# A change to a kernel

A Trainium2 kernel in Tile for eight cores. Each change is traced through the code before it is run; then its result is given, and at the end why.

## The inputs

From the reference program:

~~~python
kernel_name = 'mk_adaln_d1_jaxref_r8_4a8789'
_drawn_inputs = setup_float32
def setup_float32(seed: int=0):
    np.random.seed(seed)
    _w = jnp.asarray
    def _L0_attn_setup():
        import jax, jax.numpy as jnp
        import numpy as np
        N_HEAD = 16
        key = jax.random.key(0)
        k1, k2, k3 = jax.random.split(key, 3)
        B, T, C = (4, 256, 256)
        x = jax.random.normal(k1, (B, T, C), dtype=jnp.float32)
        w_attn = jax.random.normal(k2, (C, 3 * C), dtype=jnp.float32) * (1.0 / np.sqrt(C))
        b_attn = jnp.zeros((3 * C,), dtype=jnp.float32)
        w_proj = jax.random.normal(k3, (C, C), dtype=jnp.float32) * (1.0 / np.sqrt(C))
        b_proj = jnp.zeros((C,), dtype=jnp.float32)
        return {'x': x, 'w_attn': w_attn, 'b_attn': b_attn, 'w_proj': w_proj, 'b_proj': b_proj}
    _L0_attn_in = _L0_attn_setup()
    def _L0_ffn_setup():
        import jax, jax.numpy as jnp
        import numpy as np
        GROUP_SIZE = 64
        def ternary_quant(w_fp32, g=GROUP_SIZE):
            w = w_fp32.astype(jnp.bfloat16)
            w_g = w.reshape(-1, g)
            scale = jnp.clip(jnp.mean(jnp.abs(w_g), axis=-1, keepdims=True), 1e-08, None)
            q = jnp.clip(jnp.round(w_g / scale), -1, 1)
            w_hat = (q * scale).reshape(w.shape)
            return w + jax.lax.stop_gradient(w_hat - w)
        def rms_norm(x):
            eps = jnp.finfo(x.dtype).eps.astype(jnp.float32)
            xf = x.astype(jnp.float32)
            inv = jax.lax.rsqrt(jnp.mean(xf * xf, axis=-1, keepdims=True) + eps)
            return (xf * inv).astype(x.dtype)
        key = jax.random.key(0)
        k1, k2, k3 = jax.random.split(key, 3)
        B, S, D = (2, 256, 256)
        H = 4 * D
        x = jax.random.normal(k1, (B, S, D), dtype=jnp.float32).astype(jnp.bfloat16)
        w_gate_up = jax.random.normal(k2, (2 * H, D), dtype=jnp.float32) * 0.02
        w_proj = jax.random.normal(k3, (D, H), dtype=jnp.float32) * 0.02
        return {'x': x, 'w_gate_up': w_gate_up, 'w_proj': w_proj}
    _L0_ffn_in = _L0_ffn_setup()
    _L0_c = _w((lambda *s: np.random.randn(*s).astype(np.float32) * 0.05)(4, 256))
    _L0_wmod = _w((lambda *s: np.random.randn(*s).astype(np.float32) * 0.05)(256, 6 * 256) * 256 ** (-0.5))
    _d = {'L0_attn_x': _L0_attn_in['x'], 'L0_attn_w_attn': _L0_attn_in['w_attn'], 'L0_attn_b_attn': _L0_attn_in['b_attn'], 'L0_attn_w_proj': _L0_attn_in['w_proj'], 'L0_attn_b_proj': _L0_attn_in['b_proj'], 'L0_ffn_w_gate_up': _L0_ffn_in['w_gate_up'], 'L0_ffn_w_proj': _L0_ffn_in['w_proj'], 'L0_c': _L0_c, 'L0_wmod': _L0_wmod}
    _x0 = _d['L0_attn_x']
    _d['L0_attn_x'] = jax.random.normal(jax.random.fold_in(jax.random.key(0), 1), (4, 256, 256), dtype=_x0.dtype)
    del _x0
    return _d
def setup_float32(seed=0):
    import zlib
    import numpy as np
    out = dict(_drawn_inputs(seed))
    spreads = {'L0_attn_b_attn': (0.0, 0.293), 'L0_attn_b_proj': (0.0, 0.303)}
    factors = {}
    for name, (base, spread) in spreads.items():
        noise = np.random.default_rng([zlib.crc32(name.encode()), seed]).standard_normal(out[name].shape)
        drawn = base * np.exp(spread * noise) if base else spread * noise
        out[name] = jnp.asarray(drawn.astype(out[name].dtype))
    for name, factor in factors.items():
        out[name] = (out[name] * factor).astype(out[name].dtype)
    return out
def setup_inputs():
    return {k: jnp.asarray(v).astype(jnp.bfloat16) for k, v in setup_float32(0).items()}
~~~

## The kernel

This version passes the check below.

~~~python
from contextlib import ExitStack
import numpy as np
import concourse.bass as bass
from concourse import mybir
BF = mybir.dt.bfloat16
F32 = mybir.dt.float32
ACT = mybir.ActivationFunctionType
ALU = mybir.AluOpType
AX = mybir.AxisListType
ET = mybir.EngineType
NEG = -1.0e30
MAGIC = 12582912.0
def input_shard_spec():
    b = ("core_a", "core_b")
    r = ("core_a", "core_b", "hbm")
    return {
        "L0_attn_x": (b, None, None),
        "L0_c": (b, None),
        "L0_ffn_w_gate_up": (r, None),
        "L0_ffn_w_proj": (None, r),
    }
def _consts():
    import ml_dtypes
    c = np.zeros((2, 128, 384), np.float32)
    k = np.arange(128)
    for h in range(2):
        tok = 2 * np.arange(64) + h
        m = np.where(k[None, :] <= tok[:, None], 0.0, NEG)
        c[h, :, 128:256] = np.concatenate([m, m])
        c[h, :, 256:384] = np.concatenate([m, m])
    return c.astype(ml_dtypes.bfloat16)
def kernel(tc, ins, outs):
    nc = tc.nc
    V, S, G, T, SP = nc.vector, nc.scalar, nc.gpsimd, nc.tensor, nc.sync
    cdram = nc.inline_tensor(_consts(), name="kconst")
    groups = [list(range(8))]
    with (
        tc.sbuf_pool(name="sb", bufs=1) as sb,
        tc.psum_pool(name="ps", bufs=1) as ps,
        ExitStack() as stack,
        tc.manual_schedule(engines={ET.PE, ET.Activation, ET.DVE, ET.Pool, ET.SP}),
    ):
        def bank(name, tag, shape=(128, 512), dt=F32):
            return ps.tile(list(shape), dt, name=name, tag=tag, bufs={"s1": 4, "s2": 3, "y": 1}[tag])
        LNEXP = "natural_log_exp_and_others"
        S.preload_act_table_set(LNEXP)
        xt = sb.tile([128, 2, 256], BF, name="xt")
        SP.dma_start(out=xt[:], in_=ins["L0_attn_x"][0].rearrange("(t p) n -> p t n", p=128))
        ct = sb.tile([128, 2], BF, name="ct")
        wmod = sb.tile([128, 2, 1536], BF, name="wmod")
        wm = ins["L0_wmod"].rearrange("(p k) n -> p k n", k=2)
        S.dma_start(out=ct[:], in_=ins["L0_c"][0, :].rearrange("(p k) -> p k", k=2))
        S.dma_start(out=wmod[:, :, 0:512], in_=wm[:, :, 0:512])
        wa = sb.tile([128, 2, 768], BF, name="wa")
        wf = sb.tile([128, 768], BF, name="wf")
        SP.dma_start(
            out=wf[:, 0:512].rearrange("p (k n) -> p k n", k=2),
            in_=ins["L0_ffn_w_gate_up"].rearrange("(k p) n -> p k n", p=128),
        )
        SP.dma_start(out=wa[:], in_=ins["L0_attn_w_attn"].rearrange("(k p) n -> p k n", p=128))
        ph = T.snap(T.partition_id() % 2)
        h = SP.snap(SP.partition_id() % 2)
        ones = sb.tile([128, 128], BF, name="ones")
        V.memset(ones[:], 1.0)
        bz = sb.tile([128, 128], BF, name="bz")
        V.memset(bz[:], 0.0)
        S.dma_start(out=bz[0:6, :], in_=ins["L0_attn_b_attn"].rearrange("(a n) -> a n", a=6))
        S.dma_start(out=bz[6:8, :], in_=ins["L0_attn_b_proj"].rearrange("(a n) -> a n", a=2))
        SP.dma_start(
            out=wf[:, 512:768].rearrange("p (k n) -> p k n", k=2),
            in_=ins["L0_ffn_w_proj"].rearrange("(k p) n -> p k n", p=128),
        )
        cd = cdram[bass.ds(h, 1), :, :].rearrange("a p f -> p (a f)")
        kTx = [sb.tile([128, 2, 3, 128], BF, name="kTx%d" % p) for p in range(2)]
        for p in range(2):
            o = slice(64 - 64 * p, 128 - 64 * p)
            SP.dma_start(out=kTx[p][o].rearrange("p j t k -> p j (t k)"), in_=cd[o, :].unsqueeze(1).to_broadcast([64, 2, 384]))
        SP.dma_start(out=wmod[:, :, 512:1536], in_=wm[:, :, 512:1536])
        xo = sb.tile([128, 256], BF, name="xo")
        SP.dma_start(out=xo[:], in_=ins["L0_attn_x"][0].rearrange("(q h) n -> h q n", h=2)[bass.ds(h, 1)].rearrange("a q n -> q (a n)"))
        wp = sb.tile([128, 2, 256], BF, name="wp")
        SP.dma_start(out=wp[:], in_=ins["L0_attn_w_proj"].rearrange("(k p) n -> p k n", p=128))
        vaug = sb.tile([128, 2, 16, 17], BF, name="vaug")
        V.memset(vaug[:], 1.0)
        eps1 = sb.tile([128, 1], F32, name="eps1")
        V.memset(eps1[:], 1e-5)
        eps2 = sb.tile([128, 1], F32, name="eps2")
        V.memset(eps2[:], float(np.finfo(np.float32).eps))
        ident = sb.tile([128, 128], BF, name="ident")
        G.memset(ident[:], 1.0)
        G.affine_select(out=ident[:], in_=ident[:], pattern=[[1, 128]], base=0, channel_multiplier=-1,
                        compare_op=ALU.is_equal, fill=0.0)
        hmx = [sb.tile([128, 4, 64], BF, name="hmx%d" % p) for p in range(2)]
        cc_ = sb.tile([128, 2], F32, name="cc_")
        sg_ = sb.tile([128, 3, 2], F32, name="sg_")
        for p in range(2):
            if p:
                G.tensor_scalar(out=cc_[:], in0=ct[:], scalar1=-80.0, scalar2=None, op0=ALU.max)
            a, o = slice(64 * p, 64 * p + 64), slice(64 - 64 * p, 128 - 64 * p)
            G.memset(hmx[p][:], 1.0)
            G.affine_select(out=hmx[p][a], in_=hmx[p][a], pattern=[[-16, 4], [0, 64]], base=0, channel_multiplier=1,
                            compare_op=ALU.is_ge, fill=0.0)
            G.affine_select(out=hmx[p][a], in_=hmx[p][a], pattern=[[16, 4], [0, 64]], base=15, channel_multiplier=-1,
                            compare_op=ALU.is_ge, fill=0.0)
            G.affine_select(out=hmx[p][o], in_=hmx[p][o], pattern=[[0, 4], [1, 64]], base=0, channel_multiplier=-1,
                            compare_op=ALU.is_equal, fill=0.0)
        qTx = [sb.tile([128, 2, 2, 64], BF, name="qTx%d" % p) for p in range(2)]
        for p in range(2):
            V.memset(qTx[p][:], 1.0)
        pT = sb.tile([128, 4, 4, 2, 2, 64], BF, name="pT")
        G.memset(pT[:, :, :, 1, 0, :], 0.0)
        wmine = sb.tile([128, 768], BF, name="wmine")
        wall = sb.tile([128, 8, 512], BF, name="wall")
        wlp = sb.tile([128, 8, 256], BF, name="wlp")
        mcol = sb.tile([128, 1], BF, name="mcol")
        V.memset(mcol[:], 1.0 / 1024)
        cc = stack.enter_context(tc.collective(replica_groups=groups, shared_outs=[wall[:], wlp[:]], sems=2))
        warm = bank("warm", "y")
        def fill(n, w=128, bk=None):
            for _ in range(n):
                T.matmul((bk or warm)[:, 0:w], lhsT=ones[:], rhs=ones[:].unsqueeze(1).to_broadcast([128, w // 128, 128]), start=True, stop=True)
        fill(6, 512)
        w3 = wf[:].rearrange("p (g n) -> p g n", n=64)
        asum = sb.tile([128, 12], F32, name="asum")
        scl = sb.tile([128, 12], BF, name="scl")
        rcp = sb.tile([128, 12], F32, name="rcp")
        u_ = sb.tile([128, 12, 64], BF, name="u_")
        qt = sb.tile([128, 12, 64], BF, name="qt")
        wq = sb.tile([128, 768], BF, name="wq")
        def quant_a(g0_, g1_):
            V.tensor_reduce(out=asum[:, g0_:g1_], in_=w3[:, g0_:g1_], axis=AX.X, op=ALU.add, apply_absolute_value=True)
        def quant_s(a, b):
            G.tensor_scalar(out=scl[:, a:b], in0=asum[:, a:b], scalar1=1.0 / 64, scalar2=1e-8, op0=ALU.mult, op1=ALU.max)
            G.tensor_scalar(out=rcp[:, a:b], in0=scl[:, a:b], scalar1=1.0 + 2.0 ** -20, scalar2=None, op0=ALU.mult)
        def quant_u(a, b):
            G.tensor_tensor(out=u_[:, a:b], in0=w3[:, a:b], in1=rcp[:, a:b].unsqueeze(2).to_broadcast([128, b - a, 64]), op=ALU.mult)
        def quant_b1(a, b):
            V.tensor_scalar(out=u_[:, a:b], in0=u_[:, a:b], scalar1=1.0, scalar2=-1.0, op0=ALU.min, op1=ALU.max)
        def quant_b2(a, b):
            V.tensor_scalar(out=qt[:, a:b], in0=u_[:, a:b], scalar1=MAGIC, scalar2=-MAGIC, op0=ALU.add, op1=ALU.add)
        def quant_c(a, b):
            G.tensor_tensor(out=wq[:, a * 64:b * 64].rearrange("p (g n) -> p g n", n=64), in0=qt[:, a:b],
                            in1=scl[:, a:b].unsqueeze(2).to_broadcast([128, b - a, 64]), op=ALU.mult)
        hn = sb.tile([128, 2, 256], BF, name="hn")
        st = sb.tile([128, 2, 6], F32, name="st")
        mv = sb.tile([128, 2, 2], F32, name="mv")
        lv = sb.tile([128, 2], F32, name="lv")
        rs = sb.tile([128, 2], F32, name="rs")
        sc = sb.tile([128, 2], BF, name="sc")
        V.bn_stats(out=st[:, 0, :], in_=xt[:, 0, :])
        V.bn_stats(out=st[:, 1, :], in_=xt[:, 1, :])
        for t in range(2):
            V.bn_aggr(out=mv[:, t, :], in_=st[:, t, :])
        S.activation(out=sg_[:, 0], in_=cc_[:], func=ACT.Exp, scale=-1.0)
        S.activation(out=sg_[:, 1], in_=sg_[:, 0], func=ACT.Ln, bias=1.0)
        S.activation(out=sg_[:, 2], in_=sg_[:, 1], func=ACT.Exp, scale=-1.0)
        S.activation(out=lv[:], in_=mv[:, :, 1], func=ACT.Ln, bias=eps1[:])
        S.activation(out=rs[:], in_=lv[:], func=ACT.Exp, scale=-0.5)
        V.tensor_tensor(out=sc[:], in0=sg_[:, 2], in1=ct[:], op=ALU.mult)
        quant_a(0, 4)
        for t in range(2):
            V.tensor_scalar(out=hn[:, t, :], in0=xt[:, t, :], scalar1=mv[:, t, 0:1], scalar2=rs[:, t:t + 1],
                            op0=ALU.subtract, op1=ALU.mult)
        quant_a(4, 8)
        def modcols(mps, which, col):
            for cb in range(2):
                for k in range(2):
                    o = which * 256 + cb * 128
                    T.matmul(mps[:, col + cb:col + cb + 1], lhsT=wmod[:, k, o:o + 128], rhs=sc[:, k:k + 1],
                             start=(k == 0), stop=(k == 1))
        mc = sb.tile([128, 12], F32, name="mc")
        mps = bank("mps", "s2", (128, 4))
        hT = sb.tile([128, 2, 256], BF, name="hT")
        tps = [bank("tp%d" % cb, "s2", (128, 256)) for cb in range(2)]
        bps = bank("bps", "s1", (128, 8))
        def tpmm(t):
            for cb in range(2):
                T.matmul(tps[cb][:, t * 128:(t + 1) * 128], lhsT=hn[:, t, cb * 128:(cb + 1) * 128], rhs=ident[:],
                         start=(t == 0), stop=(t == 1))
        modcols(mps, 0, 0)
        modcols(mps, 1, 2)
        S.copy(out=mc[:, 0:2], in_=mps[:, 0:2])
        S.activation(out=mc[:, 2:4], in_=mps[:, 2:4], func=ACT.Identity, bias=1.0)
        tpmm(0)
        tpmm(1)
        T.matmul(bps[:], lhsT=bz[:], rhs=ident[:, 0:8], start=True, stop=True)
        V.tensor_scalar(out=hT[:, 0, :], in0=tps[0][:], scalar1=mc[:, 2:3], scalar2=mc[:, 0:1], op0=ALU.mult, op1=ALU.add)
        S.activation(out=hT[:, 1, :], in_=tps[1][:], func=ACT.Identity, scale=mc[:, 3:4], bias=mc[:, 1:2])
        V.tensor_copy(out=mc[:, 4:12], in_=bps[:])
        quant_a(8, 12)
        quant_s(0, 12)
        bvc = sb.tile([128, 2], BF, name="bvc")
        G.tensor_copy(out=bvc[:], in_=mc[:, 8:10])
        qe = [sb.tile([128, 2, 2, 4, 64], BF, name="qe%d" % p) for p in range(2)]
        def qmm(out, J):
            for cb in range(2):
                T.matmul(out, lhsT=wa[:, cb, J * 128:(J + 1) * 128], rhs=hT[:, cb, bass.ds(ph, 128, 2)], start=(cb == 0), stop=(cb == 1))
        def kmm(out, J):
            for cb in range(2):
                T.matmul(out, lhsT=wa[:, cb, 256 + J * 128:256 + (J + 1) * 128], rhs=hT[:, cb, :], start=(cb == 0), stop=(cb == 1))
        def evac_q(u, src, e):
            J, p = u // 2, u % 2
            r = slice(64 * p, 64 * p + 64)
            out, in_, b = qTx[p][r, J].rearrange("p c q -> p (c q)"), src[r], mc[r, 4 + J:5 + J]
            if e is S:
                S.activation(out=out, in_=in_, func=ACT.Identity, bias=b)
            else:
                e.tensor_scalar(out=out, in0=in_, scalar1=b, scalar2=None, op0=ALU.add)
        def evac_k(u, src):
            J, p = u // 2, u % 2
            r = slice(64 * p, 64 * p + 64)
            S.activation(out=kTx[p][r, J, 0:2].rearrange("p t k -> p (t k)"), in_=src[r], func=ACT.Identity, bias=mc[r, 6 + J:7 + J])
            G.tensor_copy(out=kTx[p][r, J, 2], in_=kTx[p][r, J, 0])
        def expand(u, c0, c1, e):
            J, p, n = u // 2, u % 2, c1 - c0
            e.tensor_tensor(out=qe[p][:, J, c0:c1], in0=qTx[p][:, J, c0:c1].unsqueeze(2).to_broadcast([128, n, 4, 64]),
                            in1=hmx[p][:].unsqueeze(1).to_broadcast([128, n, 4, 64]), op=ALU.mult)
        qp0 = bank("qp0", "s1", (128, 128))
        kp0 = bank("kp0", "s1", (128, 256))
        qmm(qp0[:], 0)
        kmm(kp0[:], 0)
        qk1 = bank("qk1", "y", (128, 384))
        qmm(qk1[:, 0:128], 1)
        kmm(qk1[:, 128:384], 1)
        evac_q(0, qp0[:], V)
        evac_k(0, kp0[:])
        evac_q(1, qp0[:], S)
        expand(0, 1, 2, V)
        expand(0, 0, 1, V)
        V.reciprocal(out=rcp[:], in_=rcp[:])
        quant_u(0, 8)
        evac_k(1, kp0[:])
        expand(1, 0, 2, V)
        evac_q(2, qk1[:, 0:128], S)
        evac_k(2, qk1[:, 128:384])
        quant_u(8, 12)
        vp = bank("vp", "s2", (128, 2, 256))
        def vmm(t):
            for cb in range(2):
                T.matmul(vp[:, t, :], lhsT=hT[:, cb, t * 128:(t + 1) * 128], rhs=wa[:, cb, 512:768], start=(cb == 0), stop=(cb == 1))
        vmm(0)
        vmm(1)
        nm = sb.tile([128, 4, 2, 2], BF, name="nm")
        def pass1(u, between=None):
            J, par = u // 2, u % 2
            hi = bank("hi%d" % u, "s1", (128, 2, 256))
            for p in range(2):
                T.matmul(hi[:, p, :], lhsT=qe[par][:, J, 1, 2 * p:2 * p + 2, :].rearrange("p a b -> p (a b)"),
                         rhs=kTx[par][:, J, 0:2, :].rearrange("p t k -> p (t k)"), start=(p == 0), stop=(p == 1))
            if between:
                between()
            lo = bank("lo%d" % u, "s1", (128, 2, 128))
            for p in range(2):
                T.matmul(lo[:, p, :], lhsT=qe[par][:, J, 0, 2 * p:2 * p + 2, :].rearrange("p a b -> p (a b)"),
                         rhs=kTx[par][:, J, 2, :], start=(p == 0), stop=(p == 1))
            def reduce(c):
                with nc.allow_low_precision(reason="row max rounded to bf16, used alike in numerator and denominator"):
                    V.tensor_reduce(out=nm[:, u, c, :], in_=(hi if c else lo)[:], axis=AX.X, op=ALU.max, negate=True)
            return reduce
        def pass2(u, between=None):
            J, par = u // 2, u % 2
            b1 = bank("b1%d" % u, "s2", (128, 4, 64))
            T.matmul(b1[:], lhsT=kTx[par][:, J, 1, :], rhs=qe[par][:, J, 1], start=True, stop=False)
            if between:
                between()
            b0 = bank("b0%d" % u, "s2", (128, 2, 4, 64))
            T.matmul(b0[:, 1], lhsT=kTx[par][:, J, 0, :], rhs=qe[par][:, J, 1], start=True, stop=False)
            T.matmul(b0[:, 0], lhsT=kTx[par][:, J, 2, :], rhs=qe[par][:, J, 0], start=False, stop=False)
            def shift(out, c, p, stop):
                T.matmul(out[:, 2 * p:2 * p + 2, :], lhsT=nm[:, u, c, p:p + 1].to_broadcast([128, 128]), rhs=ident[:],
                         start=False, stop=stop)
            def finish():
                for p in range(2):
                    shift(b1, 1, p, p == 1)
                S.activation(out=pT[:, u, :, 1, 1, :], in_=b1[:], func=ACT.Exp, scale=0.25)
                for p in range(2):
                    shift(b0[:, 1], 1, p, False)
                for p in range(2):
                    shift(b0[:, 0], 0, p, p == 1)
                S.activation(out=pT[:, u, :, 0].rearrange("k i c q -> k c i q"), in_=b0[:], func=ACT.Exp, scale=0.25)
            return finish
        def pv(u, yp):
            for i in range(4):
                hd = 4 * u + i
                for t in range(2):
                    T.matmul(yp[:, hd % 8, :], lhsT=pT[:, u, i, t].rearrange("k c q -> k (c q)"), rhs=vaug[:, t, hd, :],
                             start=(t == 0), stop=(t == 1))
        def quant_t0():
            wtp = bank("wtp0", "s1", (128, 512), BF)
            for rb in range(2):
                for db in range(2):
                    T.transpose(wtp[:, db * 256 + rb * 128:db * 256 + (rb + 1) * 128],
                                wq[:, rb * 256 + db * 128:rb * 256 + (db + 1) * 128], ident[:])
            state["wtp0"] = wtp
        def quant_t1():
            wtp = bank("wtp1", "s1", (128, 256), BF)
            for cb in range(2):
                T.transpose(wtp[:, cb * 128:(cb + 1) * 128], wq[:, 512 + cb * 128:512 + (cb + 1) * 128], ident[:])
            S.copy(out=wmine[:, 512:768], in_=wtp[:])
        def gather_w(i):
            dst, src, sem = ((wall, wmine[:, 0:512], cc.sems[0]), (wlp, wmine[:, 512:768], cc.sems[1]))[i]
            inc = cc.remote_dma_broadcast_einops(dst[:], src, remote_sem=sem, repeat="R p f -> S p R f")
            cc.wait_inc(sem, inc, acquire=[dst[:]])
            if i:
                stack.close()
        mc2 = sb.tile([128, 10], F32, name="mc2")
        ccb = sb.tile([128, 2], BF, name="ccb")
        gm = sb.tile([128, 4], F32, name="gm")
        gs = sb.tile([128, 4], F32, name="gs")
        gc = sb.tile([128, 4], BF, name="gc")
        bpg = sb.tile([128, 2], BF, name="bpg")
        grow = sb.tile([128, 512], BF, name="grow")
        wpg = sb.tile([128, 2, 256], BF, name="wpg")
        state = {}
        def gates_alloc():
            state["mps2"] = bank("mps2", "s2", (128, 10))
        def gates_a():
            mps2 = state["mps2"]
            modcols(mps2, 3, 0)
            modcols(mps2, 4, 2)
            modcols(mps2, 2, 4)
            modcols(mps2, 5, 6)
            for cb in range(2):
                for k in range(2):
                    T.matmul(mps2[:, 8 + cb:9 + cb], lhsT=wp[:, k, cb * 128:(cb + 1) * 128], rhs=bvc[:, k:k + 1],
                             start=(k == 0), stop=(k == 1))
        def gates_m():
            mps2 = state["mps2"]
            S.copy(out=mc2[:], in_=mps2[:])
            S.activation(out=ccb[:], in_=mps2[:, 2:4], func=ACT.Identity, bias=1.0)
        def gates_b():
            g = mc2[:, 4:8]
            G.tensor_scalar(out=gs[:], in0=g, scalar1=0.0, scalar2=0.5, op0=ALU.is_ge, op1=ALU.subtract)
            G.tensor_tensor(out=gm[:], in0=g, in1=gs[:], op=ALU.mult)
            G.tensor_scalar(out=gm[:], in0=gm[:], scalar1=0.125, scalar2=4.0, op0=ALU.max, op1=ALU.mult)
            G.tensor_tensor(out=gc[:], in0=gm[:], in1=gs[:], op=ALU.mult)
        def gates_c(g):
            if g == 0:
                state["gps"] = bank("gps", "s1")
            gps = state["gps"]
            for i in (2 * g, 2 * g + 1):
                T.matmul(gps[:, i * 128:(i + 1) * 128], lhsT=gc[:, i:i + 1].to_broadcast([128, 128]), rhs=ident[:],
                         start=True, stop=True)
        def gates_d(g):
            o, i = grow[:, g * 256:g * 256 + 256], state["gps"][:, g * 256:g * 256 + 256]
            if g == 0:
                V.tensor_copy(out=o, in_=i)
            else:
                S.copy(out=o, in_=i)
            if g == 0:
                for cb in range(2):
                    G.tensor_tensor(out=wpg[:, cb, :], in0=wp[:, cb, :], in1=grow[:, 0:256], op=ALU.mult)
        red = pass1(0)
        red(1)
        red(0)
        evac_q(3, qk1[:, 0:128], S)
        evac_k(3, qk1[:, 128:384])
        S.copy(out=vaug[:, :, :, 0:16], in_=vp[:].rearrange("p t (h d) -> p t h d", d=16))
        red = pass1(1, lambda: pass2(0)())
        expand(2, 0, 2, V)
        red(1)
        quant_b1(0, 8)
        red(0)
        quant_b2(0, 8)
        quant_c(0, 8)
        expand(3, 0, 2, V)
        red = pass1(2)
        gates_alloc()
        gates_a()
        quant_b1(8, 12)
        quant_b2(8, 12)
        red(1)
        red(0)
        gates_m()
        gates_b()
        quant_c(8, 12)
        G.tensor_tensor(out=mc[:, 10:12], in0=mc[:, 10:12], in1=mc2[:, 8:10], op=ALU.add)
        G.tensor_tensor(out=bpg[:], in0=mc[:, 10:12], in1=gc[:, 0:2], op=ALU.mult)
        pass2(1)()
        dsb = sb.tile([128, 2, 128], BF, name="dsb")
        def dsb_mm(cb):
            G.tensor_scalar(out=dsb[:, cb, :], in0=ident[:], scalar1=mc2[:, cb:cb + 1], scalar2=None, op0=ALU.mult)
        ypa = bank("ypa", "y", (128, 8, 17))
        red = pass1(3)
        red(1)
        pv(0, ypa)
        red(0)
        pass2(2)()
        yn = sb.tile([128, 256], BF, name="yn")
        yT = sb.tile([128, 2, 128], BF, name="yT")
        rc = sb.tile([128, 2, 8], F32, name="rc")
        def recip(half, yp):
            V.reciprocal(out=rc[:, half, :], in_=yp[:, :, 16])
        def norm(half, yp):
            V.tensor_tensor(out=yn[:, half * 128:(half + 1) * 128].rearrange("p (h d) -> p h d", d=16), in0=yp[:, :, 0:16],
                            in1=rc[:, half, :].unsqueeze(2).to_broadcast([128, 8, 16]), op=ALU.mult)
        fin = pass2(3, quant_t0)
        V.tensor_copy(out=wmine[:, 0:512], in_=state["wtp0"][:])
        gather_w(0)
        dsb_mm(0)
        fin()
        gates_c(0)
        gates_d(0)
        pv(1, ypa)
        recip(0, ypa)
        norm(0, ypa)
        quant_t1()
        gather_w(1)
        dsb_mm(1)
        ytp = [None, None]
        def ytrans(half):
            ytp[half] = bank("ytp%d" % half, "s2", (128, 128), BF)
            T.transpose(ytp[half][:], yn[:, half * 128:(half + 1) * 128], ident[:])
        def ycopy(half):
            V.tensor_copy(out=yT[:, half], in_=ytp[half][:])
        ypb = bank("ypb", "s1", (128, 8, 17))
        pv(2, ypb)
        pv(3, ypb)
        ytrans(0)
        recip(1, ypb)
        norm(1, ypb)
        S.copy(out=yT[:, 0], in_=ytp[0][:])
        zp = bank("zp", "s1", (128, 256))
        T.matmul(zp[:], lhsT=ident[:], rhs=xo[:], start=True, stop=False)
        for cb in range(2):
            T.matmul(zp[:, cb * 128:(cb + 1) * 128], lhsT=bpg[:, cb:cb + 1].to_broadcast([128, 128]), rhs=ident[:], start=False, stop=False)
        ytrans(1)
        ycopy(1)
        T.matmul(zp[:], lhsT=yT[:, 0, :], rhs=wpg[:, 0, :], start=False, stop=False)
        junk = bank("junk", "y")
        T.matmul(zp[:], lhsT=yT[:, 1, :], rhs=wpg[:, 1, :], start=False, stop=True)
        gates_c(1)
        gates_d(1)
        cbp = bank("cbp", "s2", (128, 256))
        for cb in range(2):
            T.matmul(cbp[:, cb * 128:(cb + 1) * 128], lhsT=ccb[:, cb:cb + 1].to_broadcast([128, 128]), rhs=ident[:], start=True, stop=True)
        cbrow = sb.tile([128, 256], BF, name="cbrow")
        S.copy(out=cbrow[:], in_=cbp[:])
        x1 = zp
        st2 = sb.tile([128, 6], F32, name="st2")
        mv2 = sb.tile([128, 2], F32, name="mv2")
        lv2 = sb.tile([128, 1], F32, name="lv2")
        rs2 = sb.tile([128, 1], F32, name="rs2")
        V.bn_stats(out=st2[:], in_=x1[:])
        V.bn_aggr(out=mv2[:], in_=st2[:])
        S.activation(out=lv2[:], in_=mv2[:, 1:2], func=ACT.Ln, bias=eps1[:])
        S.activation(out=rs2[:], in_=lv2[:], func=ACT.Exp, scale=-0.5)
        S.preload_act_table(ACT.Silu)
        h2 = sb.tile([128, 256], BF, name="h2")
        dg = sb.tile([128, 128], BF, name="dg")
        h2T = sb.tile([128, 2, 128], BF, name="h2T")
        tp2 = [bank("tp2%d" % cb, "s2", (128, 128)) for cb in range(2)]
        for cb in range(2):
            T.matmul(tp2[cb][:], lhsT=dsb[:, cb, :], rhs=ones[:], start=True, stop=False)
        fill(16, bk=junk)
        V.scalar_tensor_tensor(out=h2[:], in0=x1[:], scalar=mv2[:, 0:1], in1=cbrow[:], op0=ALU.subtract, op1=ALU.mult)
        x1s = sb.tile([128, 256], F32, name="x1s")
        S.copy(out=x1s[:], in_=x1[:])
        V.tensor_scalar(out=dg[:], in0=ident[:], scalar1=rs2[:], scalar2=None, op0=ALU.mult)
        for cb in range(2):
            T.matmul(tp2[cb][:], lhsT=h2[:, cb * 128:(cb + 1) * 128], rhs=dg[:], start=False, stop=True)
        for cb in range(2):
            V.tensor_copy(out=h2T[:, cb, :], in_=tp2[cb][:])
        fill(4, bk=junk)
        wg = wall[:]
        def wcol(db, hid):
            r, o = hid // 256, hid % 256
            return wg[:, r, db * 256 + o:db * 256 + o + 128]
        fT = sb.tile([128, 8, 128], BF, name="fT")
        sg = sb.tile([128, 8, 128], BF, name="sg")
        sq = sb.tile([128, 8, 128], BF, name="sq")
        def square(j0, j1, e):
            e.tensor_tensor(out=sq[:, j0:j1, :], in0=fT[:, j0:j1, :], in1=fT[:, j0:j1, :], op=ALU.mult)
        gps_ = [bank("gp%d" % i, "s2", (128, 2, 128)) for i in range(3)]
        gps_.append(None)
        ups_ = [None] * 4
        def gmm(ci, ten, base):
            for db in range(2):
                for j in range(2):
                    T.matmul(ten[:, j, :], lhsT=wcol(db, base + (2 * ci + j) * 128), rhs=h2T[:, db, :],
                             start=(db == 0 and j == 0), stop=(db == 1 and j == 1))
        def gate_act(ci):
            S.activation(out=sg[:, 2 * ci:2 * ci + 2, :], in_=gps_[ci][:], func=ACT.Silu)
        def upp_mul(ci):
            V.tensor_tensor(out=fT[:, 2 * ci:2 * ci + 2, :], in0=ups_[ci][:], in1=sg[:, 2 * ci:2 * ci + 2, :], op=ALU.mult)
        def gate(ci):
            if gps_[ci] is None:
                gps_[ci] = bank("gp%d" % ci, "s2", (128, 2, 128))
            gmm(ci, gps_[ci], 0)
            gate_act(ci)
        def upp(ci):
            ups_[ci] = bank("up%d" % ci, "s1", (128, 2, 128))
            gmm(ci, ups_[ci], 1024)
            upp_mul(ci)
        ups_[0] = bank("up0", "s1", (128, 2, 128))
        for db in range(2):
            for ten, base in ((gps_[0], 0), (ups_[0], 1024)):
                for j in range(2):
                    T.matmul(ten[:, j, :], lhsT=wcol(db, base + j * 128), rhs=h2T[:, db, :],
                             start=(db == 0 and j == 0), stop=(db == 1 and j == 1))
        gate_act(0)
        upp_mul(0)
        square(0, 2, V)
        gate(1)
        upp(1)
        square(2, 4, G)
        gate(2)
        gate(3)
        S.preload_act_table_set(LNEXP)
        upp(2)
        square(4, 5, G)
        upp(3)
        ssp = bank("ssp", "s2", (128, 1))
        fp = bank("fp", "s1", (128, 256))
        def ssm(js):
            for j in js:
                T.matmul(ssp[:], lhsT=sq[:, j, :], rhs=mcol[:], start=(j == 0), stop=(j == 7))
        def fpm(js):
            for j in js:
                T.matmul(fp[:], lhsT=fT[:, j, :], rhs=wlp[:, j, :], start=(j == 0), stop=(j == 7))
        square(5, 8, V)
        fpm(range(0, 8))
        ssm(range(0, 8))
        li = sb.tile([128, 1], F32, name="li")
        ri = sb.tile([128, 1], F32, name="ri")
        S.activation(out=li[:], in_=ssp[:], func=ACT.Ln, bias=eps2[:])
        S.activation(out=ri[:], in_=li[:], func=ACT.Exp, scale=-0.5)
        fpg = sb.tile([128, 256], F32, name="fpg")
        ot = sb.tile([128, 256], BF, name="ot")
        V.tensor_tensor(out=fpg[:], in0=fp[:], in1=grow[:, 256:512], op=ALU.mult)
        V.scalar_tensor_tensor(out=ot[:], in0=fpg[:], scalar=ri[:], in1=x1s[:], op0=ALU.mult, op1=ALU.add)
        oall = sb.tile([128, 8, 256], BF, name="oall")
        ov = outs[0].rearrange("b (p h) c -> p b (h c)", h=2)
        edges = (0, 16, 48, 80, 112, 128)
        pieces = [slice(a, b) for a, b in zip(edges, edges[1:])]
        with tc.collective(replica_groups=groups, shared_outs=[oall[:]], sems=5) as cc:
            for pc, sem in zip(pieces, cc.sems):
                inc = cc.remote_dma_broadcast_einops(oall[pc], ot[pc], remote_sem=sem, repeat="R p f -> S p R f")
                cc.wait_inc(sem, inc, acquire=[oall[pc]])
        for pc, e in zip(pieces, (SP, S, SP, S, SP)):
            e.dma_start(out=ov[pc], in_=oall[pc].rearrange("p (b h) c -> p b (h c)", h=2))
~~~

## The check

Each version is built for the chip and then run in the instruction-level simulator with its race detector on. The run must end, and the outputs must be finite and agree with the reference within bounds. A version can fail by a data race, a semaphore race, a deadlock, NaN or inf, wrong values, a read of memory that it has not written, or a refusal by the build. The simulator fills memory that was never written with NaN and refuses most reads of bytes that still belong to an earlier tile. Tile gives a tile its slot at its first write; tiles of one tag take their slots in the order in which the code first writes them, while other ready work may be reordered; a deadlock over slots is found when the kernel is built. The race detector takes semaphore waits and drains, with what follows from them, as order. Queue order serves between TensorE's matmuls and transposes, except in the row-tile case below; on another engine it does not order a compute instruction's write after an earlier compute instruction's read, whatever the distance. It also counts as data races, when nothing orders them, two engines on one PSUM bank and 32-partition quadrant, reads included; two matmuls from different row tiles of one tiling mode into one bank and quadrant; and two Pool instructions in which different Q7 cores both read or both write the same 16 partitions, the cores being counted from each operand's start partition. A wait on an engine's compute instruction covers its earlier compute instructions. Most reads of SBUF or PSUM bytes last written under another tensor's name are refused, padding included.

## Change 1, to the kernel above

~~~diff
--- before.py
+++ after.py
@@ -219,7 +219,7 @@
         kp0 = bank("kp0", "s1", (128, 256))
         qmm(qp0[:], 0)
         kmm(kp0[:], 0)
-        qk1 = bank("qk1", "y", (128, 384))
+        qk1 = bank("qk1", "s2", (128, 384))
         qmm(qk1[:, 0:128], 1)
         kmm(qk1[:, 128:384], 1)
         evac_q(0, qp0[:], V)
@@ -234,7 +234,7 @@
         evac_q(2, qk1[:, 0:128], S)
         evac_k(2, qk1[:, 128:384])
         quant_u(8, 12)
-        vp = bank("vp", "s2", (128, 2, 256))
+        vp = bank("vp", "y", (128, 2, 256))
         def vmm(t):
             for cb in range(2):
                 T.matmul(vp[:, t, :], lhsT=hT[:, cb, t * 128:(t + 1) * 128], rhs=wa[:, cb, 512:768], start=(cb == 0), stop=(cb == 1))
@@ -313,20 +313,16 @@
         wpg = sb.tile([128, 2, 256], BF, name="wpg")
         state = {}
         def gates_alloc():
-            state["mps2"] = bank("mps2", "s2", (128, 10))
+            state["mps2"] = bank("mps2", "s2", (128, 8))
         def gates_a():
             mps2 = state["mps2"]
             modcols(mps2, 3, 0)
             modcols(mps2, 4, 2)
             modcols(mps2, 2, 4)
             modcols(mps2, 5, 6)
-            for cb in range(2):
-                for k in range(2):
-                    T.matmul(mps2[:, 8 + cb:9 + cb], lhsT=wp[:, k, cb * 128:(cb + 1) * 128], rhs=bvc[:, k:k + 1],
-                             start=(k == 0), stop=(k == 1))
         def gates_m():
             mps2 = state["mps2"]
-            S.copy(out=mc2[:], in_=mps2[:])
+            S.copy(out=mc2[:, 0:8], in_=mps2[:])
             S.activation(out=ccb[:], in_=mps2[:, 2:4], func=ACT.Identity, bias=1.0)
         def gates_b():
             g = mc2[:, 4:8]
@@ -355,8 +351,8 @@
         red(0)
         evac_q(3, qk1[:, 0:128], S)
         evac_k(3, qk1[:, 128:384])
+        red = pass1(1, lambda: pass2(0)())
         S.copy(out=vaug[:, :, :, 0:16], in_=vp[:].rearrange("p t (h d) -> p t h d", d=16))
-        red = pass1(1, lambda: pass2(0)())
         expand(2, 0, 2, V)
         red(1)
         quant_b1(0, 8)
@@ -367,23 +363,26 @@
         red = pass1(2)
         gates_alloc()
         gates_a()
-        quant_b1(8, 12)
-        quant_b2(8, 12)
         red(1)
         red(0)
         gates_m()
         gates_b()
-        quant_c(8, 12)
         G.tensor_tensor(out=mc[:, 10:12], in0=mc[:, 10:12], in1=mc2[:, 8:10], op=ALU.add)
         G.tensor_tensor(out=bpg[:], in0=mc[:, 10:12], in1=gc[:, 0:2], op=ALU.mult)
         pass2(1)()
         dsb = sb.tile([128, 2, 128], BF, name="dsb")
         def dsb_mm(cb):
             G.tensor_scalar(out=dsb[:, cb, :], in0=ident[:], scalar1=mc2[:, cb:cb + 1], scalar2=None, op0=ALU.mult)
-        ypa = bank("ypa", "y", (128, 8, 17))
+        ypab = bank("ypa", "y", (128, 138))
+        ypa = ypab[:, 0:136].rearrange("p (h d) -> p h d", d=17)
         red = pass1(3)
         red(1)
         pv(0, ypa)
+        for cb in range(2):
+            for k in range(2):
+                T.matmul(ypab[:, 136 + cb:137 + cb], lhsT=wp[:, k, cb * 128:(cb + 1) * 128], rhs=bvc[:, k:k + 1],
+                         start=(k == 0), stop=(k == 1))
+        S.copy(out=mc2[:, 8:10], in_=ypab[:, 136:138])
         red(0)
         pass2(2)()
         yn = sb.tile([128, 256], BF, name="yn")
@@ -396,16 +395,19 @@
                             in1=rc[:, half, :].unsqueeze(2).to_broadcast([128, 8, 16]), op=ALU.mult)
         fin = pass2(3, quant_t0)
         V.tensor_copy(out=wmine[:, 0:512], in_=state["wtp0"][:])
+        quant_b1(8, 12)
         gather_w(0)
-        dsb_mm(0)
         fin()
         gates_c(0)
+        quant_b2(8, 12)
+        quant_c(8, 12)
         gates_d(0)
         pv(1, ypa)
         recip(0, ypa)
         norm(0, ypa)
         quant_t1()
         gather_w(1)
+        dsb_mm(0)
         dsb_mm(1)
         ytp = [None, None]
         def ytrans(half):
~~~

### Trace

1. Hunks in order.
 - `qk1` moves from tag "y" (1 buffer) to "s2" (3 buffers), still (128, 384) F32.
 - `vp` moves from "s2" to "y", (128, 2, 256).
 - `mps2` shrinks from 10 columns to 8. The four `wp`/`bvc` matmuls leave `gates_a`, and `gates_m` copies only into `mc2[:, 0:8]`.
 - The `vaug` copy moves below `pass1(1, ...)`.
 - `quant_b1/b2/c(8, 12)` leave the region after `pass1(2)`. `ypa` becomes a view of `ypab`, (128, 138). The `wp`/`bvc` matmuls go to columns 136 and 137 after `pv(0, ypa)`, with `S.copy(out=mc2[:, 8:10], ...)`.
 - `quant_b1` moves beside `gather_w(0)`, `quant_b2`/`quant_c` after `gates_c(0)`, and `dsb_mm(0)` after `gather_w(1)`.

2. Tag "s2", three slots. First writes now run mps, tp0, tp1, qk1, b10, b00, mps2, b11, b01, b12, b02, b13, b03.
 - qk1 takes the slot of mps, whose readers are the two ScalarE writes to `mc[:, 0:4]`. These precede `qmm(qk1...)` and depend only on `modcols`.
 - b10 takes tp0's slot and b00 takes tp1's. Their readers, the two writes of `hT`, come before the q matmuls.
 - mps2 takes qk1's slot. qk1's last readers, `evac_q(3, ...)` and `evac_k(3, ...)`, stand before `pass1(1, ...)`, and mps2 is first written after `pass1(2)`.
 - Later b11 needs b10 and b01 needs b00, both already read by the Exp of `pass2(0)()`. b12 follows mps2, whose readers are in `gates_m`.
 No cycle appears. Bytes: 384 * 4 = 1536, inside one 2048-byte bank.

3. Tag "y", one slot: warm, vp, ypa, junk.
 - vp holds 512 F32 = 2048 bytes, exactly one bank. It is first written by `vmm(0)`, after the `fill(6, 512)` writes of warm. No engine reads warm, so TensorE order suffices.
 - vp is released by the `vaug` copy. Does moving that copy hold up TensorE? ScalarE meets the two Exp instructions of `pass2(0)` first. Those need `nm` for u = 0, written by `red(1)`, `red(0)` before, plus `qe[0]` and `kTx[0]`. None needs vaug.
 - ypa's first write, in `pv(0, ypa)`, comes after the copy in program order and reads vaug anyway.
 - junk is first written by `fill(16, bk=junk)`, long after `norm(0, ypa)`.
 The chain is linear.

4. `vaug` consumers: the first read is `pv(0, ypa)`. The copy is still above it, so columns 0:16 are filled and column 16 holds the memset 1.0.

5. `ypab`: 138 F32 = 552 bytes, one bank. `ypab[:, 0:136].rearrange("p (h d) -> p h d", d=17)` gives 8 heads of 17, and `yp[:, :, 16]` indexes that view properly.
 Could the added `start` matmuls damage the sums of `pv(0)`? The Trainium skill's PSUM page says `first_mm` clears the written-bits of the whole bank over the quadrants, not the data. Every group in `pv` closes at t = 1 before the next opens, and the added pairs at columns 136 and 137 likewise open and close by themselves. `pv(1)` later starts each of its own columns. The data at 136:138 remains until ScalarE reads it.
 The bank conflict between that ScalarE read and `pv(1)` is a same-tensor, same-bank pair, which Tile serializes.

6. Quantiser move. `quant_t0` transposes `wq` columns 0:512, from groups 0 to 8; those were finished by `quant_c(0, 8)`. `quant_t1` transposes columns 512:768, groups 8 to 12. The moved `quant_b1(8, 12)`, `quant_b2(8, 12)` and `quant_c(8, 12)` all precede `quant_t1()`. `u_[:, 8:12]` comes from `quant_u(8, 12)`, well before. The order of producers is kept.

7. `dsb_mm(0)` now follows `gather_w(1)`. `dsb` is first read by the `tp2` matmuls, much later, and `mc2[:, 0:2]` is written by `gates_m`. This closes.

8. Who writes `mc2[:, 8:10]` before its first read? `mc2` is `[128, 10]`, allocated once in the bufs=1 pool, with no memset. Its writers are now `S.copy(out=mc2[:, 0:8], in_=mps2[:])` in `gates_m` and `S.copy(out=mc2[:, 8:10], in_=ypab[:, 136:138])`.
 The reader is `G.tensor_tensor(out=mc[:, 10:12], in0=mc[:, 10:12], in1=mc2[:, 8:10], op=ALU.add)`, an unchanged line that stands after `gates_b()`, before `pass2(1)()`. The second copy stands after `pass1(3)`, `red(1)` and `pv(0, ypa)`, which is later in the program.

9. Could the dependence tracking still put the copy first? Dependences follow traced order: the GpSimd read is traced first, so the pair is a write after a read, and the ScalarE copy is made to wait for the read. The GpSimd instruction finds only columns 0:8 written. Columns 8 and 9 of all 128 partitions are untouched bytes. No other line writes them, under this name or any other in this pool, before that read.

10. What follows from the read: `mc[:, 10:12]` receives the sum, `bpg` its product with `gc[:, 0:2]`, and `bpg` is the stationary operand of two matmuls into `zp`. With the NaN fill the residual row would become NaN, then `bn_stats`, `h2` and `ot`. The first event in that chain is the read of two never-written columns; the NaN is its consequence.

11. Shape check of the copies: `mc2[:, 0:8]` against `mps2` 8 columns, and `mc2[:, 8:10]` against two columns, agree. ScalarE may read PSUM, and GpSimd's operands stay in SBUF.

12. Weighing: the slot changes, the shared ypa bank and the moved quantiser steps close. The read of `mc2[:, 8:10]` before its only writer is certain on every schedule. The forecast is a failure as a read of memory not yet written; showing up as NaN is the nearest alternative name for the same fault.

Verdict before the run: it reads memory that it has not written, or goes out of bounds (chance of passing: 3 in 100).

### Result

The version read memory that it had not written, or went out of bounds.

~~~text
concourse.bass_interp.WorkerFailure: Worker process crashed during simulation: 1 (exit code 1), 2 (exit code 1), 3 (exit code 1), 4 (exit code 1), 5 (exit code 1), 6 (exit code 1), 7 (exit code 1), 8 (exit code 1)
Worker 1 raised RuntimeError: Attempt to read data for sbuf tensor mc2_265 (id: 50) accessed memory that's uninitialized
(The other workers' errors are in this exception's `raised`, and on stderr.)
~~~

## Trying a fix

Step 8 found it. The message's `mc2_265` is `mc2`, whose columns 8:10 the GpSimd add reads before their only writer, the new ScalarE copy from `ypab`. The repair moves that add and the `bpg` product behind the copy, keeping the matmuls in the `ypab` bank.

~~~diff
--- before.py
+++ after.py
@@ -368,6 +368,4 @@
         gates_m()
         gates_b()
-        G.tensor_tensor(out=mc[:, 10:12], in0=mc[:, 10:12], in1=mc2[:, 8:10], op=ALU.add)
-        G.tensor_tensor(out=bpg[:], in0=mc[:, 10:12], in1=gc[:, 0:2], op=ALU.mult)
         pass2(1)()
         dsb = sb.tile([128, 2, 128], BF, name="dsb")
@@ -384,4 +382,6 @@
                          start=(k == 0), stop=(k == 1))
         S.copy(out=mc2[:, 8:10], in_=ypab[:, 136:138])
+        G.tensor_tensor(out=mc[:, 10:12], in0=mc[:, 10:12], in1=mc2[:, 8:10], op=ALU.add)
+        G.tensor_tensor(out=bpg[:], in0=mc[:, 10:12], in1=gc[:, 0:2], op=ALU.mult)
         red(0)
         pass2(2)()
~~~

The two GpSimd instructions are now traced after both writers of `mc2`, and still before the `zp` matmuls read `bpg`. No tile or byte is added. GpSimd waits for `pv(0, ypa)` and the four `wp` matmuls, none of which needs a later GpSimd instruction, so no cycle forms. A bank fault of the larger change, hidden by the early crash, is the remaining risk, and looks small. Chance of passing: 90 in 100.

The patched version passed the check.

The run confirms that the add finds `mc2[:, 8:10]` written, and that no second fault shows in the simulator; the patched version was not run on a chip. The patch cures the fault. It keeps every part of the change and gives up only the early place of two GpSimd instructions, which now wait for the copy behind `pv(0, ypa)`.

## Why change 1 failed

The deciding rule, that memory never written may as a rule not be read, comes from the check. Before the change, `S.copy(out=mc2[:], in_=mps2[:])` in `gates_m` wrote all ten columns ahead of the add, which protected it. By the code a chip would be harmed too (not run): the add would take whatever bytes lie there, and `bpg` carries them into `zp`.

The trace in hindsight. The forecast was right, and step 8 decided it; step 9 rightly showed that dependence tracking cannot reverse the pair. The patched version keeps the slot swap of `qk1` and `vp`, the shared `ypab` bank, and the moved quantiser and `dsb_mm(0)`, so in the simulator the doubts of steps 2 to 7 are settled. The NaN chain of step 10 was not run, because the read itself was refused.

To carry over. When a change narrows a copy into a tile and fills the remaining columns from a later instruction, list every reader of those columns and check that each stands after the new writer, unchanged lines included.
